# A change to a kernel

A Trainium2 kernel in Tile. Each change is traced through the code before it is run; then its result is given, and at the end why.

## The kernel

This version passes the check below.

~~~python
from contextlib import ExitStack
import concourse.bass as bass
import concourse.tile as tile
from concourse import mybir
from concourse.masks import make_identity
from concourse._compat import with_exitstack
F32 = mybir.dt.float32
BF16 = mybir.dt.bfloat16
F16 = mybir.dt.float16
I32 = mybir.dt.int32
U8 = mybir.dt.uint8
AF = mybir.ActivationFunctionType
ALU = mybir.AluOpType
AX = mybir.AxisListType
PSUM = bass.MemoryType.PSUM
DRAM = bass.MemoryType.DRAM
P = 128
EPS = 1e-5
BIG = float(2.0**100)
@with_exitstack
def tile_adaln_ffn(
    ctx: ExitStack,
    tc: tile.TileContext,
    x: bass.AP,
    bias: bass.AP,
    null_kv: bass.AP,
    mask: bass.AP,
    g_in: bass.AP,
    null_bias: bass.AP,
    wq: bass.AP,
    wkv: bass.AP,
    wo: bass.AP,
    g_out: bass.AP,
    norm_w: bass.AP,
    router_w: bass.AP,
    router_b: bass.AP,
    fc1: bass.AP,
    fc1_b: bass.AP,
    fc2: bass.AP,
    fc2_b: bass.AP,
    out: bass.AP,
):
    nc = tc.nc
    B, N, D = x.shape
    H = 2 * bias.shape[0]
    DH = null_kv.shape[1]
    E, _, F = fc1.shape
    NT = B * N
    TT = NT // P
    CAP = NT // E
    DC = D // P
    FC = F // P
    QB = N // P
    HP = H // 2
    NC = P // E
    CR = TT // NC
    G = CAP // P
    scale = DH ** -0.5
    assert 2 * DH == P and DC == QB == G == 4 and N == D == CAP == 512
    ext = [P * (q + 1) for q in range(QB)]
    off = [sum(ext[:q]) for q in range(QB)]
    SW = off[-1] + ext[-1]
    PB = 3 * (QB - 1) + QB
    toff = [sum(QB - k for k in range(kb)) for kb in range(QB)]
    TB = SW // P
    SQ = 32
    SN = P // SQ
    x_t = x.rearrange("b n d -> (b n) d")
    out_t = out.rearrange("b n d -> (b n) d")
    dram = ctx.enter_context(tc.tile_pool(name="dram", bufs=1, space=DRAM))
    table = dram.tile([NT, D], F32, name="table")
    gtab = dram.tile([NT, E], F32, name="gtab")
    ctab = dram.tile([E * TT, P], F32, name="ctab")
    keep = ctx.enter_context(tc.tile_pool(name="keep", bufs=1))
    ident = keep.tile([P, P], F32, name="ident")
    make_identity(nc, ident)
    lt = keep.tile([P, E, TT], F32, name="lt")
    ones = keep.tile([P, P], F32, name="ones")
    nc.vector.memset(ones, 1.0)
    same = keep.tile([P, P], F32, name="same")
    same_v = same.rearrange("p (e c) -> p e c", c=NC)
    nc.gpsimd.affine_select(
        out=same_v, in_=ones.rearrange("p (e c) -> p e c", c=NC), pattern=[[-NC, E], [0, NC]],
        compare_op=ALU.is_ge, fill=0.0, base=0, channel_multiplier=1,
    )
    nc.gpsimd.affine_select(
        out=same_v, in_=same_v, pattern=[[NC, E], [0, NC]],
        compare_op=ALU.is_ge, fill=0.0, base=NC - 1, channel_multiplier=-1,
    )
    ahead_of = keep.tile([P, P], F32, name="ahead_of")
    nc.gpsimd.affine_select(
        out=ahead_of, in_=same, pattern=[[1, P]], compare_op=ALU.is_ge, fill=0.0,
        base=-1, channel_multiplier=-1,
    )
    same16 = keep.tile([P, P], F16, name="same16")
    nc.vector.tensor_copy(same16, same)
    ahead16 = keep.tile([P, P], F16, name="ahead16")
    nc.vector.tensor_copy(ahead16, ahead_of)
    bits = keep.tile([P, 31], I32, name="bits")
    for k in range(31):
        nc.vector.memset(bits[:, k : k + 1], 1 << k)
    class Pinned:
        def __init__(self, engine):
            self.engine = engine
        def __getattr__(self, name):
            made = getattr(self.engine, name)
            return lambda *args, **kwargs: tc.keep_in_program_order(made(*args, **kwargs))
    te, ve, se = Pinned(nc.tensor), Pinned(nc.vector), Pinned(nc.scalar)
    with ExitStack() as st:
        const = st.enter_context(tc.tile_pool(name="const", bufs=1))
        work = st.enter_context(tc.tile_pool(name="work", bufs=2))
        xnp = st.enter_context(tc.tile_pool(name="xnp", bufs=QB))
        small = st.enter_context(tc.tile_pool(name="small", bufs=4))
        seq = st.enter_context(tc.tile_pool(name="seq", bufs=2))
        biasp = st.enter_context(tc.tile_pool(name="biasp", bufs=2))
        probs = st.enter_context(tc.tile_pool(name="probs", bufs=2))
        probd = st.enter_context(tc.tile_pool(name="probd", bufs=1))
        probt = st.enter_context(tc.tile_pool(name="probt", bufs=1))
        qap = st.enter_context(tc.tile_pool(name="qap", bufs=2))
        outp = st.enter_context(tc.tile_pool(name="outp", bufs=2 * HP))
        ps_s = st.enter_context(tc.tile_pool(name="ps_s", bufs=4, space=PSUM))
        ps_t = st.enter_context(tc.tile_pool(name="ps_t", bufs=1, space=PSUM))
        ps_m = st.enter_context(tc.tile_pool(name="ps_m", bufs=3, space=PSUM))
        wkv_c = wkv.rearrange("(c p) n -> p c n", p=P)
        wvk_sb = const.tile([P, DC, 2 * DH], F32, name="wvk_sb")
        g_in_sb = const.tile([P, DC], F32, name="g_in_sb")
        wq_sb = const.tile([P, DC, H * DH], F32, name="wq_sb")
        nb_sb = const.tile([P, H], F32, name="nb_sb")
        nn_sb = const.tile([P, H], F32, name="nn_sb")
        vk_col = const.tile([P, 1], F32, name="vk_col")
        nv_col = const.tile([P, 1], F32, name="nv_col")
        wo_sb = const.tile([P, HP, D], F32, name="wo_sb")
        g_out_sb = const.tile([P, D], F32, name="g_out_sb")
        nw_sb = const.tile([P, D], F32, name="nw_sb")
        rw_sb = const.tile([P, DC, E], F32, name="rw_sb")
        rb_sb = const.tile([P, E], F32, name="rb_sb")
        nc.scalar.dma_start(out=g_in_sb, in_=g_in)
        for j in range(2):
            nc.scalar.dma_start(
                out=wvk_sb[:, :, j * DH : (j + 1) * DH], in_=wkv_c[:, :, (1 - j) * DH : (2 - j) * DH]
            )
            nc.scalar.dma_start(
                out=vk_col[j * DH : (j + 1) * DH, :],
                in_=null_kv[1 - j].rearrange("(d o) -> d o", o=1),
            )
        for c in range(DC):
            nc.scalar.dma_start(out=wq_sb[:, c, :], in_=wq[c * P : (c + 1) * P, :])
        nc.scalar.dma_start(out=nb_sb, in_=null_bias.partition_broadcast(P))
        for j in range(2):
            nc.scalar.dma_start(
                out=nv_col[j * DH : (j + 1) * DH, :], in_=null_kv[1].rearrange("(d o) -> d o", o=1)
            )
        nc.scalar.dma_start(out=wo_sb, in_=wo.rearrange("(c p) n -> p c n", p=P))
        nc.scalar.dma_start(out=g_out_sb, in_=g_out.partition_broadcast(P))
        nc.scalar.dma_start(out=nw_sb, in_=norm_w.partition_broadcast(P))
        nc.scalar.dma_start(out=rw_sb, in_=router_w.rearrange("(c p) e -> p c e", p=P))
        nc.scalar.dma_start(out=rb_sb, in_=router_b.partition_broadcast(P))
        mhalf = const.tile([P, 1], F32, name="mhalf")
        nc.vector.memset(mhalf, -0.5)
        one_sb = const.tile([P, P], BF16, name="one_sb")
        nc.vector.memset(one_sb, 0.0)
        for j in range(2):
            nc.vector.memset(one_sb[j * DH : j * DH + 1, :], 1.0)
        kms = []
        for i in range(2):
            km = const.tile([P, N], BF16, name=f"km{i}")
            nc.vector.memset(km, 0.0)
            kms.append(km)
        class Norm:
            def __init__(self, tag):
                self.tag = tag
            def column(self, name, n=1):
                return small.tile([P, n], F32, name=f"{self.tag}_{name}", tag=f"{self.tag}_{name}")
            def inv_sqrt(self, src, mul):
                t = self.column("t")
                ve.tensor_scalar(t, src, mul, EPS, ALU.mult, ALU.add)
                r = self.column("r")
                nc.gpsimd.tensor_tensor(r, t, mhalf, ALU.pow)
                return r
            def measure(self, src):
                self.src = src
                s6 = self.column("s6", nc.vector.BN_STATS_DIM)
                ve.bn_stats(s6, src)
                self.mv = self.column("mv", nc.vector.BN_AGGR_DIM)
                ve.bn_aggr(self.mv, s6)
                self.r = self.inv_sqrt(self.mv[:, 1:2], 1.0)
            def apply(self, dst):
                ve.tensor_scalar(dst, self.src, self.mv[:, 0:1], self.r, ALU.subtract, ALU.mult)
        def load_bias(p):
            bt = biasp.tile([P, 2, SW], F32, name=f"bias_{p}", tag="bias")
            nc.sync.dma_start(out=bt, in_=bias[p % HP])
            for q in range(QB):
                diag = bt[:, :, off[q] + ext[q] - P : off[q] + ext[q]]
                nc.gpsimd.affine_select(
                    out=diag, in_=diag, pattern=[[0, 2], [-1, P]],
                    compare_op=ALU.is_ge, fill=-BIG, base=0, channel_multiplier=1,
                )
            return bt
        class Sequence:
            def __init__(self, b):
                self.b = b
                self.xts, self.xns, self.ots, self.xfs, self.zs, self.zps = {}, {}, [], {}, {}, {}
            def load(self, t):
                b = self.b
                rows = slice(b * N + t * P, b * N + (t + 1) * P)
                xt = work.tile([P, D], F32, name=f"x_{b}_{t}", tag="x")
                nc.sync.dma_start(out=xt, in_=x_t[rows, :])
                nc.sync.dma_start(out=out_t[rows, :], in_=xt)
                self.xts[t] = xt
            def turn(self, t):
                if t == 0:
                    self.xnt = seq.tile([P, DC, N], F32, name=f"xnt_{self.b}", tag="xnt")
                tp = ps_t.tile([P, DC, P], F32, name=f"xtp_{self.b}_{t}", tag="t")
                for c in range(DC):
                    te.transpose(tp[:, c, :], self.xns[t][:, c * P : (c + 1) * P], ident)
                ve.tensor_tensor(
                    self.xnt[:, :, t * P : (t + 1) * P], tp,
                    g_in_sb.unsqueeze(2).to_broadcast([P, DC, P]), ALU.mult,
                )
            def mask(self):
                m8 = small.tile([DH + 1, N], U8, name=f"m8_{self.b}", tag="m8", bufs=1)
                self.km = kms[self.b % 2]
                for r in (0, DH):
                    nc.sync.dma_start(out=m8[r : r + 1, :], in_=mask[self.b : self.b + 1, :])
                for r in (0, DH):
                    ve.tensor_scalar(
                        self.km[r : r + 1, :], m8[r : r + 1, :], BIG, -BIG, ALU.mult, ALU.add
                    )
            def keys_values(self, i):
                if i == 0:
                    self.ka = seq.tile([P, N], F32, name=f"ka_{self.b}", tag="ka")
                    self.vt = seq.tile([DH, N], F32, name=f"vt_{self.b}", tag="vt")
                toks = slice(i * N // 2, (i + 1) * N // 2)
                kp = ps_m.tile([P, N // 2], F32, name=f"kp_{self.b}_{i}", tag="m")
                for c in range(DC):
                    te.matmul(
                        kp, wvk_sb[:, c, :], self.xnt[:, c, toks], start=(c == 0), stop=(c == DC - 1)
                    )
                se.activation(self.ka[DH:, toks], kp[DH:, :], AF.Identity, bias=vk_col[DH:, :])
                ve.tensor_scalar(self.vt[:, toks], kp[:DH, :], vk_col[:DH, :], None, ALU.add)
                nc.sync.dma_start(out=self.ka[:DH, toks], in_=self.ka[DH:, toks])
            def turn_values(self):
                tp = ps_t.tile([P, QB, DH], F32, name=f"vtp_{self.b}", tag="t")
                for t in range(QB):
                    te.transpose(tp[:, t, :], self.vt[:, t * P : (t + 1) * P], ident[:DH, :DH])
                self.vp = seq.tile([P, QB, DH], F32, name=f"vp_{self.b}", tag="vp")
                se.copy(self.vp, tp)
            def project(self, t, i):
                b = self.b
                if i == 0:
                    self.zs[t] = work.tile([P, D], F32, name=f"z_{b}_{t}", tag="z")
                cols = slice(i * D // 2, (i + 1) * D // 2)
                op = ps_m.tile([P, D // 2], F32, name=f"op_{b}_{t}_{i}", tag="m")
                for c in range(HP):
                    te.matmul(
                        op, self.ots[c][:, t * P : (t + 1) * P], wo_sb[:, c, cols],
                        start=(c == 0), stop=(c == HP - 1),
                    )
                    if c == HP // 2 - 1:
                        yield
                se.copy(self.zs[t][:, cols], op)
            def project_part(self, t, cs):
                b = self.b
                op = ps_m.tile([P, D], F32, name=f"opp_{b}_{t}_{cs[0]}", tag="m")
                for c in cs:
                    te.matmul(
                        op, self.ots[c][:, t * P : (t + 1) * P], wo_sb[:, c, :],
                        start=(c == cs[0]), stop=(c == cs[-1]),
                    )
                if cs[0] == 0:
                    self.zps[t] = xnp.tile([P, D], F32, name=f"zp_{b}_{t}", tag="xn")
                    se.copy(self.zps[t], op)
                else:
                    self.zs[t] = self.zps[t]
                    ve.tensor_tensor(self.zs[t], op, self.zps[t], ALU.add)
            def turn_router(self, t):
                b = self.b
                xf = self.xfs.pop(t)
                self.rp = ps_m.tile([P, DC, P], F32, name=f"xfp_{b}_{t}", tag="m")
                for c in range(DC):
                    te.transpose(self.rp[:, c, :], xf[:, c * P : (c + 1) * P], ident)
                self.xft = work.tile([P, DC, P], F32, name=f"xft_{b}_{t}", tag="xft")
                se.copy(self.xft, self.rp)
            def logits(self, t):
                lp = self.rp[:, 0, :E]
                for c in range(DC):
                    te.matmul(
                        lp, self.xft[:, c, :], rw_sb[:, c, :], start=(c == 0), stop=(c == DC - 1)
                    )
                ve.tensor_tensor(lt[:, :, self.b * QB + t], lp, rb_sb, ALU.add)
        class InNorm:
            def __init__(self, sq, t):
                self.sq, self.t, self.norm = sq, t, Norm("ln")
            def a(self):
                self.norm.measure(self.sq.xts.pop(self.t))
            def b(self):
                xn = xnp.tile([P, D], F32, name=f"xn_{self.sq.b}_{self.t}", tag="xn")
                self.norm.apply(xn)
                self.sq.xns[self.t] = xn
            def c(self):
                pass
            d = c
        class OutNorm:
            def __init__(self, sq, t):
                self.sq, self.t, self.norm = sq, t, Norm("lo")
            def a(self):
                self.z = self.sq.zs.pop(self.t)
                self.norm.measure(self.z)
            def b(self, tail=False):
                self.norm.apply(self.z)
                (nc.vector if tail else nc.gpsimd).tensor_tensor(self.z, self.z, g_out_sb, ALU.mult)
            def c(self):
                sq, t = self.sq, self.t
                self.xf = work.tile([P, D], F32, name=f"xf_{sq.b}_{t}", tag="xf")
                ss = small.tile([P, 1], F32, name=f"ss_{sq.b}_{t}", tag="ss")
                se.activation(self.xf, self.z, AF.Square, accum_out=ss)
                self.rr = Norm("rms").inv_sqrt(ss, 1.0 / D)
            def d(self):
                sq, t = self.sq, self.t
                ve.scalar_tensor_tensor(self.xf, self.z, self.rr, nw_sb, ALU.mult, ALU.mult)
                row = sq.b * N + t * P
                nc.sync.dma_start(out=table[row : row + P, :], in_=self.xf)
                sq.xfs[t] = self.xf
        class Pair:
            def __init__(self, sq, hp):
                self.sq, self.hp = sq, hp
                self.name = f"{sq.b}_{hp}"
                self.sps = {}
            def queries(self):
                qp = ps_m.tile([P, N], F32, name=f"qp_{self.name}", tag="m")
                for c in range(DC):
                    te.matmul(
                        qp, wq_sb[:, c, self.hp * P : (self.hp + 1) * P], self.sq.xnt[:, c, :],
                        start=(c == 0), stop=(c == DC - 1),
                    )
                    if c == DC // 2 - 1:
                        yield
                self.qa = qap.tile([P, N], F32, name=f"qa_{self.name}", tag="qa")
                se.activation(self.qa, qp, AF.Copy, scale=scale)
            def scores(self, *blocks):
                sq = self.sq
                sps = [
                    ps_s.tile([P, N], F32, name=f"sp_{self.name}_{j}_{blocks[0]}", tag="s")
                    for j in range(2)
                ]
                halves = [slice(j * DH, (j + 1) * DH) for j in range(2)]
                at = 0
                for q in blocks:
                    w = ext[q]
                    for j in range(2):
                        te.matmul(
                            sps[j][:, at : at + w], one_sb[halves[j], :], sq.km[halves[j], :w],
                            start=True, stop=False,
                        )
                    for j in range(2):
                        te.matmul(
                            sps[j][:, at : at + w], self.qa[halves[j], q * P : (q + 1) * P],
                            sq.ka[halves[j], :w], start=False, stop=True,
                        )
                    self.sps[q] = [sps[j][:, at : at + w] for j in range(2)]
                    at += w
            def reduce(self, q, bias_t):
                if q == QB - 1:
                    self.pt = probs.tile([P, 2, PB, P], F32, name=f"p_{self.name}", tag="p")
                    self.nm = small.tile([P, 2, QB], F32, name=f"nm_{self.name}", tag="nm")
                    self.sm = small.tile([P, 2, QB], F32, name=f"sm_{self.name}", tag="sm")
                def blocks(a):
                    return a.rearrange("p (k c) -> p k c", c=P)
                for j in range(2):
                    h = 2 * self.hp + j
                    ve.tensor_tensor_reduce(
                        out=self.row(j, q), in0=blocks(self.sps[q][j]),
                        in1=blocks(bias_t[:, j, off[q] : off[q] + ext[q]]),
                        scale=-1.0, scalar=nn_sb[:, h : h + 1], op0=ALU.add, op1=ALU.min,
                        accum_out=self.nm[:, j, q : q + 1],
                    )
            def row(self, j, q):
                return self.pt[:, j, q : q + 3 * q + 1 : 3, :]
            def exps(self, q):
                for j in range(2):
                    cols = self.row(j, q)
                    se.activation(
                        cols, cols, AF.Exp, bias=self.nm[:, j, q : q + 1], scale=-1.0,
                        accum_out=self.sm[:, j, q : q + 1],
                    )
            def sums(self):
                hp = self.hp
                ne = small.tile([P, 2, QB], F32, name=f"ne_{self.name}", tag="ne")
                ve.tensor_tensor(
                    ne, self.nm, nb_sb[:, 2 * hp : 2 * hp + 2].unsqueeze(2).to_broadcast([P, 2, QB]),
                    ALU.add,
                )
                se.activation(ne, ne, AF.Exp)
                ve.tensor_tensor(self.sm, self.sm, ne, ALU.add)
                self.rs = small.tile([P, 2, QB], F32, name=f"rs_{self.name}", tag="rs")
                ve.reciprocal(self.rs, self.sm)
            def normalize(self, *qs):
                for q in qs:
                    for j in range(2):
                        cols, r = self.row(j, q), self.rs[:, j, q : q + 1]
                        if q > 1:
                            se.activation(cols, cols, AF.Copy, scale=r)
                        else:
                            ve.tensor_scalar_mul(cols, cols, r)
            def turn(self):
                sq = probd.tile([P, SN, 2, TB, SQ], F32, name=f"sq_{self.name}", tag="sq")
                self.ptt = probt.tile([P, SN, 2, TB, SQ], F32, name=f"pt_{self.name}", tag="pt")
                for at, to, n in ((0, 0, 7), (8, 7, 2), (12, 9, 1)):
                    for j in range(2):
                        ve.transpose(
                            sq[:, :, j, to : to + n, :].rearrange("p b n i -> p n b i"),
                            self.pt[:, j, at : at + n, :].rearrange("p n (b i) -> p n b i", i=SQ),
                        )
                for a in range(SN):
                    for b in range(SN):
                        nc.sync.dma_start(
                            out=self.ptt[b * SQ : (b + 1) * SQ, a], in_=sq[a * SQ : (a + 1) * SQ, b]
                        )
            def turn_last(self):
                self.ptt = probt.tile([P, SN, 2, TB, SQ], F32, name=f"pt_{self.name}", tag="pt")
                for j in range(2):
                    for i, kbs in enumerate(((0,), (1,), (2, 3))):
                        todo = [(kb, q) for kb in kbs for q in range(kb, QB)]
                        pool, tag = ((ps_t, "t"), (ps_s, "s"))[i % 2]
                        tp = pool.tile([P, len(todo), P], F32, name=f"tp_{j}_{i}", tag=tag)
                        for n, (kb, q) in enumerate(todo):
                            te.transpose(tp[:, n, :], self.pt[:, j, 3 * kb + q, :], ident)
                        to = toff[kbs[0]]
                        dst = self.ptt[:, :, j, to : to + len(todo), :].rearrange("p a n i -> p n a i")
                        src = tp.rearrange("p n (a i) -> p n a i", i=SQ)
                        if i % 2 == 0:
                            se.copy(dst, src)
                        else:
                            ve.tensor_copy(dst, src)
            def attend(self):
                ap = ps_m.tile([P, N], F32, name=f"ap_{self.name}", tag="m")
                for kb in range(QB):
                    for j in range(2):
                        te.matmul(
                            ap[j * DH : (j + 1) * DH, kb * P :], self.sq.vp[:, kb, :],
                            self.ptt[:, :, j, toff[kb] : toff[kb] + QB - kb, :].rearrange(
                                "p a n i -> p n a i"
                            ),
                            start=(kb == 0), stop=(kb == QB - 1),
                        )
                ot = outp.tile([P, N], F32, name=f"ot_{self.name}", tag="ot")
                se.activation(ot, ap, AF.Identity, bias=nv_col)
                self.sq.ots.append(ot)
        def steps(*parts):
            for part in parts:
                if hasattr(part, "__next__"):
                    yield from part
                else:
                    part()
                yield
        def some(todo, n=None):
            while n is None or n > 0:
                if next(todo, todo) is todo:
                    return
                n = None if n is None else n - 1
        seqs = {b: Sequence(b) for b in range(B)}
        end = B - 1
        halves, norms, routes, first, ins, loads = {}, {}, {}, {}, {}, {}
        early = HP - 3
        for b in range(B):
            at = b * HP
            if b:
                beside = (
                    {1: (0,), 2: (1,), 3: (2,), 4: (3,), 5: (4, 5), 6: (6,), 7: (7,)} if b < end
                    else {1: (0, 1), 2: (2, 3), 3: (4, 5), 4: (6, 7)}
                )
                for k, hs in beside.items():
                    halves[at + k] = [(b - 1, h) for h in hs]
                for t, k in enumerate((3, 5, 6, 8) if b < end else (2, 3, 4, 5)):
                    norms[at + k] = (b - 1, t)
                for t, k in enumerate((4, 6, 7, 10) if b < end else (3, 4, 5, 6)):
                    routes[at + k] = (b - 1, t)
            if b + 1 <= end:
                ts, ks, v = ((0, 1, 2, 3), (2, 4), 5) if b else ((1, 2, 3, 4), (3, 5), 6)
                for t, k in enumerate(ts):
                    first.setdefault(at + k, []).append(lambda b=b, t=t: seqs[b + 1].turn(t))
                for i, k in enumerate(ks):
                    first.setdefault(at + k, []).append(lambda b=b, i=i: seqs[b + 1].keys_values(i))
                first.setdefault(at + v, []).append(lambda b=b: seqs[b + 1].turn_values())
                first.setdefault(at + 4, []).append(lambda b=b: seqs[b + 1].mask())
            if b + 2 <= end:
                for t, k in enumerate((1, 2, 4, 7) if b else (4, 5, 6, 7)):
                    ins[at + k] = [(b + 2, t)]
        ins[0], ins[1] = [(1, 0), (1, 1)], [(1, 2), (1, 3)]
        for p, tiles in ins.items():
            loads.setdefault(max(p - 2, -1), []).extend(tiles)
        for t in range(QB):
            seqs[0].load(t)
        biases = {0: load_bias(0)}
        ve.tensor_scalar_mul(vk_col, vk_col, -1.0)
        ve.tensor_scalar_mul(nn_sb, nb_sb, -1.0)
        seqs[0].mask()
        for pair in ((0, 1), (2, 3)):
            begun = [InNorm(seqs[0], t) for t in pair]
            for n in begun:
                n.a()
            for n in begun:
                n.b()
        for t in range(QB):
            seqs[0].turn(t)
        for i in range(2):
            seqs[0].keys_values(i)
        seqs[0].turn_values()
        ahead = Pair(seqs[0], 0)
        some(ahead.queries())
        for b, t in loads.get(-1, ()):
            seqs[b].load(t)
        now, behind, turned = None, None, None
        for p in range(B * HP + 1):
            b, hp = divmod(p, HP)
            now, ahead = ahead, None
            if p + 1 < B * HP:
                biases[p + 1] = load_bias(p + 1)
                ahead = Pair(seqs[(p + 1) // HP], (p + 1) % HP)
            for c, t in loads.get(p, ()):
                seqs[c].load(t)
            bt = biases.pop(p, None)
            chains = [InNorm(seqs[c], t) for c, t in ins.get(p, ())]
            if p in norms:
                chains.append(OutNorm(seqs[norms[p][0]], norms[p][1]))
            second = steps(*[seqs[c].project(*divmod(h, 2)) for c, h in halves.get(p, ())])
            asked = ahead.queries() if ahead else steps()
            if now:
                now.scores(3)
                now.scores(2, 0)
                now.reduce(3, bt)
                now.exps(3)
            if turned:
                turned.attend()
            if now:
                now.reduce(2, bt)
                now.reduce(0, bt)
                now.exps(2)
                now.exps(0)
                if behind:
                    behind.turn()
            else:
                behind.turn_last()
            some(asked, 1)
            if now:
                now.scores(1)
            some(asked)
            for n in chains:
                n.a()
            if now:
                now.reduce(1, bt)
                now.exps(1)
            for n in chains:
                n.b()
            if now:
                now.sums()
            if p in routes:
                seqs[routes[p][0]].turn_router(routes[p][1])
            some(second, 1)
            for part in first.get(p, ()):
                part()
            if now:
                now.normalize(3, 2, 1, 0)
            for n in chains:
                n.c()
            some(second, 2)
            if p in routes:
                seqs[routes[p][0]].logits(routes[p][1])
            some(second)
            for t in {HP - 2: (0,), HP - 1: (1,), HP: (2, 3)}.get(p - end * HP, ()):
                seqs[end].project_part(t, range(early))
            for n in chains:
                n.d()
            if not now:
                behind.attend()
            turned, behind = behind, now
        last = seqs[end]
        ve = nc.vector
        se = nc.scalar
        for t in range(QB):
            last.project_part(t, range(early, HP))
            n = OutNorm(last, t)
            n.a()
            n.b(tail=True)
            n.c()
            n.d()
        for t in range(QB):
            last.turn_router(t)
            last.logits(t)
    wp1 = ctx.enter_context(tc.tile_pool(name="wp1", bufs=4))
    wp2 = ctx.enter_context(tc.tile_pool(name="wp2", bufs=6))
    rt = ctx.enter_context(tc.tile_pool(name="rt", bufs=1))
    FQ = 4
    FW = F // 2 // FQ
    def weights(e):
        w1, w2 = [], []
        for i in range(FQ):
            w = wp1.tile([P, DC, 2, FW], F32, name=f"w1_{e}_{i}", tag="w1")
            for h in range(2):
                at = h * F // 2 + i * FW
                nc.sync.dma_start(
                    out=w[:, :, h, :], in_=fc1[e, :, at : at + FW].rearrange("(c p) f -> p c f", p=P)
                )
            w1.append(w)
        for i in range(FQ):
            w = wp2.tile([P, FC // FQ, D], F32, name=f"w2_{e}_{i}", tag="w2")
            nc.sync.dma_start(
                out=w, in_=fc2[e, i * (F // FQ) : (i + 1) * (F // FQ), :].rearrange("(c p) d -> p c d", p=P)
            )
            w2.append(w)
        return w1, w2
    blk = rt.tile([P, E, G], F32, name="blk")
    ridx = rt.tile([P, E, G], I32, name="ridx")
    slot = rt.tile([P, G], F32, name="slot")
    nc.gpsimd.iota(slot, pattern=[[P, G]], base=0, channel_multiplier=1,
                   allow_small_or_imprecise_dtypes=True)
    e64 = rt.tile([P, E, G], F32, name="e64")
    nc.gpsimd.iota(e64, pattern=[[TT, E], [0, G]], base=0, channel_multiplier=0,
                   allow_small_or_imprecise_dtypes=True)
    b1_sb = rt.tile([P, E, FC], F32, name="b1_sb")
    nc.sync.dma_start(out=b1_sb, in_=fc1_b.rearrange("p (e c) -> p e c", e=E))
    sel = rt.tile([P, CR, P], F32, name="sel")
    gate = rt.tile([P, E, TT], F32, name="gate")
    first = weights(0)
    xg_p = ctx.enter_context(tc.tile_pool(name="xg_p", bufs=2))
    sp = ctx.enter_context(tc.tile_pool(name="sp", bufs=2))
    hid = ctx.enter_context(tc.tile_pool(name="hid", bufs=FC))
    yp = ctx.enter_context(tc.tile_pool(name="yp", bufs=3))
    te, ve = Pinned(nc.tensor), Pinned(nc.vector)
    def find(e):
        cg = sp.tile([P, G, P], F32, name=f"cg_{e}", tag="cg")
        for g in range(G):
            nc.gpsimd.indirect_dma_start(
                out=cg[:, g, :], out_offset=None, in_=ctab[:, :],
                in_offset=bass.IndirectOffsetOnAxis(ap=ridx[:, e, g : g + 1], axis=0),
            )
        return cg
    def fetch(e, cg):
        ve.tensor_tensor(cg, cg, slot.unsqueeze(2).to_broadcast([P, G, P]), ALU.is_le)
        wi = sp.tile([P, G], F32, name=f"wi_{e}", tag="wi")
        ve.tensor_reduce(wi, cg, AX.X, ALU.add)
        tok = sp.tile([P, G], I32, name=f"tok_{e}", tag="tok", bufs=3)
        ve.scalar_tensor_tensor(tok, blk[:, e, :], float(P), wi, ALU.mult, ALU.add)
        xg = xg_p.tile([P, G, D], F32, name=f"xg_{e}", tag="xg")
        for g in range(G):
            nc.gpsimd.indirect_dma_start(
                out=xg[:, g, :], out_offset=None, in_=table[:, :],
                in_offset=bass.IndirectOffsetOnAxis(ap=tok[:, g : g + 1], axis=0),
            )
        return tok, xg
    with ExitStack() as st:
        big = st.enter_context(tc.tile_pool(name="big", bufs=1))
        sm = st.enter_context(tc.tile_pool(name="sm", bufs=2))
        ps_c = st.enter_context(tc.tile_pool(name="ps_c", bufs=2, space=PSUM))
        ps_w = st.enter_context(tc.tile_pool(name="ps_w", bufs=2, space=PSUM))
        CN = CR * P
        l2 = big.tile([P, CR, P], F32, name="l2")
        lt_v = lt.rearrange("p e (c r) -> p (e c) r", r=CR)
        for i in range(CR // 4):
            tp = ps_w.tile([P, 4, P], F32, name=f"ltp_{i}", tag="w")
            for r in range(4):
                nc.tensor.transpose(tp[:, r, :], lt_v[:, :, 4 * i + r], ident)
            if i % 2 == 0:
                nc.scalar.copy(l2[:, 4 * i : 4 * i + 4, :], tp)
            else:
                nc.vector.tensor_copy(l2[:, 4 * i : 4 * i + 4, :], tp)
        l2 = l2.rearrange("p r i -> p (r i)")
        def count(flags, than, op, red):
            nc.vector.tensor_scalar(flags, l2, than, None, op, ALU.add, accum_out=red)
        gt = sel.rearrange("p r i -> p (r i)")
        cand = None
        for k in range(31, -1, -1):
            red = sm.tile([P, 1], F16, name=f"red_{k}", tag="red")
            count(gt, 0.0 if cand is None else cand.bitcast(F32), ALU.is_ge, red)
            cnt = ps_c.tile([P, 1], F32, name=f"cnt_{k}", tag="cnt")
            nc.tensor.matmul(cnt, same16, red, start=True, stop=True)
            nxt = sm.tile([P, 1], I32, name=f"cand_{k}", tag="cand", bufs=3)
            if cand is None:
                nc.vector.tensor_scalar(nxt, cnt, float(CAP), -1.0, ALU.is_lt, ALU.mult)
                nc.vector.tensor_tensor(nxt, nxt, bits[:, 30:31], ALU.bitwise_xor)
            else:
                if k > 0:
                    up = sm.tile([P, 1], I32, name=f"up_{k}", tag="up")
                    nc.vector.tensor_tensor(up, cand, bits[:, k - 1 : k], ALU.bitwise_xor)
                else:
                    up = cand
                back = sm.tile([P, 1], I32, name=f"back_{k}", tag="back")
                nc.vector.tensor_scalar(
                    back, cnt, float(CAP), float(1 << k), ALU.is_lt, ALU.mult
                )
                nc.vector.tensor_tensor(nxt, up, back, ALU.bitwise_xor)
            cand = nxt
        thr = cand.bitcast(F32)
        eq = big.tile([P, CN], F32, name="eq")
        red2 = sm.tile([P, 2], F16, name="red2")
        count(gt, thr, ALU.is_gt, red2[:, 0:1])
        count(eq, thr, ALU.is_equal, red2[:, 1:2])
        offp = ps_c.tile([P, 3], F32, name="offp", tag="offp", bufs=1)
        nc.tensor.matmul(offp[:, 0:2], ahead16, red2, start=True, stop=True)
        nc.tensor.matmul(offp[:, 2:3], same16, red2[:, 0:1], start=True, stop=True)
        offs = sm.tile([P, 2], F32, name="offs")
        nc.vector.tensor_copy(offs, offp[:, 0:2])
        room = sm.tile([P, 1], F32, name="room")
        nc.vector.tensor_scalar(room, offp[:, 2:3], -1.0, float(CAP), ALU.mult, ALU.add)
        one_v = ones[:, 0:1].to_broadcast([P, CN])
        s_gt = l2
        ve.tensor_tensor_scan(s_gt, one_v, gt, 0.0, ALU.mult, ALU.add)
        s_eq = big.tile([P, CN], F32, name="s_eq")
        ve.tensor_tensor_scan(s_eq, one_v, eq, 0.0, ALU.mult, ALU.add)
        upto = big.tile([P, CR, P], F32, name="upto")
        upto_f = upto.rearrange("p r i -> p (r i)")
        ve.tensor_scalar(upto_f, s_eq, offs[:, 1:2], room, ALU.add, ALU.min)
        ve.scalar_tensor_tensor(upto_f, s_gt, offs[:, 0:1], upto_f, ALU.add, ALU.add)
        ctab_v = ctab.rearrange("(p r) i -> p (r i)", r=CR)
        nc.sync.dma_start(out=ctab_v[0:NC, :], in_=upto_f[0:NC, :])
        nc.scalar.dma_start(out=ctab_v[NC:, :], in_=upto_f[NC:, :])
        spread = l2.rearrange("p (i r) -> p i r", r=CR)
        def tile_ends(es):
            n = es.stop - es.start
            rows = slice(es.start * NC, es.stop * NC)
            ve.tensor_tensor(
                spread[:, rows, :], ident[:, rows].unsqueeze(2).to_broadcast([P, n * NC, CR]),
                upto[:, :, P - 1].unsqueeze(1).to_broadcast([P, n * NC, CR]), ALU.mult,
            )
            ends = ps_w.tile([P, n, TT], F32, name=f"ends_{es.start}", tag="w")
            te.matmul(
                ends, ones, spread[:, rows, :].rearrange("p (e c) r -> p e (c r)", c=NC),
                start=True, stop=True,
            )
            return ends
        def slot_tiles(e, ends):
            flags = hid.tile([P, G, TT], F32, name=f"flags_{e}", tag="h")
            ve.tensor_tensor(
                flags, ends.unsqueeze(1).to_broadcast([P, G, TT]),
                slot.unsqueeze(2).to_broadcast([P, G, TT]), ALU.is_le,
            )
            ve.tensor_reduce(blk[:, e, :], flags, AX.X, ALU.add)
            ve.tensor_tensor(ridx[:, e, :], blk[:, e, :], e64[:, e, :], ALU.add)
        slot_tiles(0, tile_ends(slice(0, 1))[:, 0, :])
        cg = find(0)
        groups = []
        for es in (slice(1, E // 2), slice(E // 2, E)):
            ends = tile_ends(es)
            kept = yp.tile([P, es.stop - es.start, TT], F32, name=f"kept_{es.start}", tag="y")
            nc.scalar.copy(kept, ends)
            groups.append((es, kept))
        ve.tensor_scalar(s_eq, s_eq, offs[:, 1:2], room, ALU.add, ALU.is_le)
        ve.tensor_tensor(eq, eq, s_eq, ALU.mult)
        ve.tensor_tensor(gt, gt, eq, ALU.add)
        slot_tiles(1, groups[0][1][:, 0, :])
        here = fetch(0, cg)
    xe_p = ctx.enter_context(tc.tile_pool(name="xe_p", bufs=1))
    up = ctx.enter_context(tc.tile_pool(name="up", bufs=2))
    ps_x = ctx.enter_context(tc.tile_pool(name="ps_x", bufs=1, space=PSUM))
    ps_a = ctx.enter_context(tc.tile_pool(name="ps_a", bufs=2, space=PSUM))
    ps_r = ctx.enter_context(tc.tile_pool(name="ps_r", bufs=3, space=PSUM))
    def other_slot_tiles(i):
        es, kept = groups[i]
        for g in range(G):
            flags = sp.tile([P, es.stop - es.start, TT], F32, name=f"flags_{i}_{g}", tag="cg")
            ve.tensor_scalar(flags, kept, slot[:, g : g + 1], None, ALU.is_le)
            ve.tensor_reduce(blk[:, es, g], flags, AX.X, ALU.add)
        ve.tensor_tensor(ridx[:, es, :], blk[:, es, :], e64[:, es, :], ALU.add)
    def over_e(a):
        return a.unsqueeze(1).to_broadcast([P, E, TT])
    def shares():
        top = sp.tile([P, TT], F32, name="top", bufs=1)
        ve.tensor_reduce(top, lt.rearrange("p e t -> p t e"), AX.X, ALU.max)
        ve.tensor_tensor(gate, lt, over_e(top), ALU.subtract)
        nc.scalar.activation(gate, gate, AF.Exp)
        yield
        gate_v = gate.rearrange("p e (c r) -> p r (e c)", r=CR)
        for i in range(CR // 4):
            tp = ps_x.tile([P, 4, P], F32, name=f"selp_{i}", tag="x")
            for r in range(4):
                te.transpose(tp[:, r, :], sel[:, 4 * i + r, :], ident)
            part = gate_v[:, 4 * i : 4 * i + 4, :]
            ve.tensor_tensor(part, part, tp, ALU.mult)
        yield
        gs = sp.tile([P, TT], F32, name="gs", bufs=1)
        ve.tensor_reduce(gs, gate.rearrange("p e t -> p t e"), AX.X, ALU.add)
        none = sp.tile([P, TT], F32, name="none", bufs=1)
        ve.tensor_scalar(none, gs, 0.0, None, ALU.is_equal)
        ve.tensor_tensor(gs, gs, none, ALU.add)
        ve.reciprocal(gs, gs)
        share = sp.tile([P, TT, E], F32, name="share", bufs=1)
        ve.tensor_tensor(share.rearrange("p t e -> p e t"), gate, over_e(gs), ALU.mult)
        nc.gpsimd.dma_start(out=gtab.rearrange("(t p) e -> p t e", p=P), in_=share)
        yield
    HC, HD, HT = FC // 2, DC // 2, CAP // 2
    class Expert:
        def __init__(self, e, ws):
            self.e = e
            self.w1, self.w2 = ws
            self.sums, self.hs = {}, {}
            self.b2 = sp.tile([P, D], F32, name=f"b2_{e}", tag="b2")
            nc.sync.dma_start(out=self.b2, in_=fc2_b[e].partition_broadcast(P))
        def turn(self, g):
            if g == 0:
                self.xe = xe_p.tile([P, DC, CAP], F32, name=f"xe_{self.e}", tag="xe")
            tp = ps_x.tile([P, DC, P], F32, name=f"xgp_{self.e}_{g}", tag="x")
            for c in range(DC):
                te.transpose(tp[:, c, :], self.xg[:, g, c * P : (c + 1) * P], ident)
            dst = self.xe[:, :, g * P : (g + 1) * P]
            if self.e == 0 and g % 2 == 1:
                nc.scalar.copy(dst, tp)
            else:
                ve.tensor_copy(dst, tp)
        def slot_sums(self):
            b = [[self.xe[:, i * HD : (i + 1) * HD, j * HT : (j + 1) * HT] for j in range(2)]
                 for i in range(2)]
            t = xe_p.tile([P, 4, HD, HT], F32, name=f"xt_{self.e}", tag="xt")
            t1, t2, t3, t4 = [t[:, i] for i in range(4)]
            ve.tensor_tensor(t1, b[0][1], b[0][0], ALU.subtract)
            ve.tensor_tensor(t2, b[1][1], t1, ALU.subtract)
            ve.tensor_tensor(t3, b[1][1], b[0][1], ALU.subtract)
            ve.tensor_tensor(t4, b[1][0], t2, ALU.subtract)
            self.b, self.t = b, (t1, t2, t3, t4)
        def weight_sums(self, i):
            w = self.w1[i]
            a = [[w[:, k * HD : (k + 1) * HD, h] for k in range(2)] for h in range(2)]
            t = wp1.tile([P, 4, HD, FW], F32, name=f"ws_{self.e}_{i}", tag="ws", bufs=3)
            s1, s2, s3, s4 = [t[:, i] for i in range(4)]
            ve.tensor_tensor(s1, a[1][0], a[1][1], ALU.add)
            ve.tensor_tensor(s2, s1, a[0][0], ALU.subtract)
            ve.tensor_tensor(s3, a[0][0], a[1][0], ALU.subtract)
            ve.tensor_tensor(s4, a[0][1], s2, ALU.subtract)
            self.sums[i] = a, (s1, s2, s3, s4)
        def first_layer(self, f):
            i, k = divmod(f, HC // FQ)
            a, (s1, s2, s3, s4) = self.sums[i]
            b, (t1, t2, t3, t4) = self.b, self.t
            cols = slice(k * P, (k + 1) * P)
            name = f"{self.e}_{f}"
            def product(out, w, x, start=True):
                for c in range(HD):
                    te.matmul(
                        out, w[:, c, cols], x[:, c, :],
                        start=start and c == 0, stop=(c == HD - 1), skip_group_check=not start,
                    )
            def bank(pool, tag):
                return pool.tile([P, HT], F32, name=f"{tag}_{name}_{len(self.hs)}", tag=tag)
            pa, pb, pc = bank(ps_a, "pa"), bank(ps_r, "r"), bank(ps_a, "pc")
            product(pa, a[0][0], b[0][0])
            product(pb, s2, t2)
            u2 = up.tile([P, HT], F32, name=f"u2_{name}", tag="u2")
            nc.scalar.copy(u2, pa)
            ve.tensor_tensor(u2, u2, pb, ALU.add)
            product(pc, s1, t1)
            pd = bank(ps_r, "r")
            product(pd, s3, t3)
            u3 = up.tile([P, HT], F32, name=f"u3_{name}", tag="u3")
            ve.tensor_tensor(u3, u2, pd, ALU.add)
            low = hid.tile([P, CAP], F32, name=f"h_{self.e}_{f}", tag="h")
            high = hid.tile([P, CAP], F32, name=f"h_{self.e}_{HC + f}", tag="h")
            ve.tensor_tensor(high[:, HT:], u3, pc, ALU.add)
            pe = bank(ps_r, "r")
            product(pe, a[1][1], t4)
            ve.tensor_tensor(high[:, :HT], u3, pe, ALU.add)
            product(pa, a[0][1], b[1][0], start=False)
            product(pc, s4, b[1][1], start=False)
            ve.tensor_tensor(low[:, HT:], u2, pc, ALU.add)
            lb, hb = [b1_sb[:, self.e, h * HC + f : h * HC + f + 1] for h in range(2)]
            nc.scalar.activation(high, high, AF.Gelu, bias=hb)
            nc.scalar.activation(low[:, :HT], pa, AF.Gelu, bias=lb)
            nc.scalar.activation(low[:, HT:], low[:, HT:], AF.Gelu, bias=lb)
            self.hs[f], self.hs[HC + f] = low, high
        def second_layer(self, g, between=None):
            py = ps_r.tile([P, D], F32, name=f"py_{self.e}_{g}", tag="r")
            for f in range(FC):
                i, k = divmod(f, FC // FQ)
                te.matmul(
                    py, self.hs[f][:, g * P : (g + 1) * P], self.w2[i][:, k, :],
                    start=(f == 0), stop=(f == FC - 1),
                )
                if between and f == HC - 1:
                    between()
            y = yp.tile([P, D], F32, name=f"ye_{self.e}_{g}", tag="y")
            ve.tensor_tensor(y, py, self.b2, ALU.add)
            ve.tensor_scalar_mul(y, y, self.gg[:, g, self.e : self.e + 1])
            nc.gpsimd.indirect_dma_start(
                out=out_t, out_offset=bass.IndirectOffsetOnAxis(ap=self.tok[:, g : g + 1], axis=0),
                in_=y[:, :], in_offset=None, compute_op=ALU.add,
            )
    now = Expert(0, first)
    now.tok, now.xg = here
    now.weight_sums(0)
    for g in range(G):
        now.turn(g)
    now.slot_sums()
    share = shares()
    for e in range(E):
        nxt, todo = None, {}
        if e + 1 < E:
            cg = find(e + 1)
            nxt = Expert(e + 1, weights(e + 1))
        def next_tokens():
            if nxt:
                nxt.tok, nxt.xg = fetch(e + 1, cg)
        def gates():
            now.gg = sp.tile([P, G, E], F32, name=f"gg_{e}", tag="gg")
            for g in range(G):
                nc.gpsimd.indirect_dma_start(
                    out=now.gg[:, g, :], out_offset=None, in_=gtab[:, :],
                    in_offset=bass.IndirectOffsetOnAxis(ap=now.tok[:, g : g + 1], axis=0),
                )
        def sums(i):
            return lambda: now.weight_sums(i)
        def some_share():
            next(share)
        after = (
            {0: (sums(1),), 1: (some_share,), 2: (sums(2),), 3: (sums(3),), 4: (some_share,),
             5: (some_share, gates), 6: (next_tokens,)} if e == 0
            else {0: (gates,), 2: (sums(3),), 4: (next_tokens,)}
        )
        for f in range(HC):
            now.first_layer(f)
            for part in after.get(f, ()):
                part()
        for g in range(G):
            def beside():
                if e == 0 and g < 2:
                    other_slot_tiles(g)
                if nxt and g < G // 2:
                    nxt.turn(2 * g)
                elif nxt and g == G // 2:
                    nxt.slot_sums()
                if nxt and g > 0:
                    nxt.weight_sums(g - 1)
            now.second_layer(g, beside)
            if nxt and g < G // 2:
                nxt.turn(2 * g + 1)
        now = nxt
def kernel(**inputs):
    import numpy as np
    import concourse.bacc as bacc
    from concourse.bass_utils import run_bass_kernel_spmd as run
    def a(name):
        return np.asarray(inputs[name])
    E, F, D = a("L0_ffn_fc1_weight").shape
    bias = a("fside_16xSxS_0")
    bias = bias.reshape(bias.shape[0] // 2, 2, -1, P, bias.shape[2])
    bias = np.concatenate(
        [bias[:, :, q, :, : P * (q + 1)] for q in range(bias.shape[2])], axis=-1
    ).transpose(0, 2, 1, 3)
    given = [
        ("x", a("x")),
        ("bias", bias),
        ("null_kv", a("cond_64")),
        ("mask", a("mask_BxS_bk0")),
        ("g_in", a("L0_cond_g_in").reshape(-1, P).T),
        ("null_bias", a("L0_cond_null_attn_bias")),
        ("wq", a("L0_cond_Wq")),
        ("wkv", a("L0_cond_Wkv")),
        ("wo", a("L0_cond_Wo")),
        ("g_out", a("L0_cond_g_out")),
        ("norm_w", a("L0_ffn_norm_weight")),
        ("router_w", a("L0_ffn_router_weight").T),
        ("router_b", a("L0_ffn_router_bias")),
        ("fc1", a("L0_ffn_fc1_weight").transpose(0, 2, 1)),
        ("fc1_b", a("L0_ffn_fc1_bias").reshape(E * F // P, P).T),
        ("fc2", a("L0_ffn_fc2_weight").transpose(0, 2, 1)),
        ("fc2_b", a("L0_ffn_fc2_bias")),
    ]
    nc = bacc.Bacc("TRN2", target_bir_lowering=False, num_devices=1)
    arrays, args = {}, []
    for name, value in given:
        value = np.ascontiguousarray(value)
        arrays[f"in_{name}_dram"] = value
        args.append(
            nc.dram_tensor(
                f"in_{name}_dram", value.shape, mybir.dt.from_np(value.dtype), kind="ExternalInput"
            ).ap()
        )
    args.append(
        nc.dram_tensor("out_0_dram", a("x").shape, mybir.dt.float32, kind="ExternalOutput").ap()
    )
    with tile.TileContext(nc) as tc:
        tile_adaln_ffn(tc, *args)
    r = run(nc, [arrays], core_ids=[0])
    return r.results[0]["out_0_dram"]
~~~

## The check

Each version is built for the chip and then run in the instruction-level simulator with its race detector on. The run must end, and the outputs must be finite and agree with the reference within bounds. A version can fail by a data race, a semaphore race, a deadlock, NaN or inf, wrong values, a read of memory that it has not written, or a refusal by the build. The simulator fills memory that was never written with NaN and refuses most reads of bytes that still belong to an earlier tile. Tile gives a tile its slot at its first write; tiles of one tag take their slots in the order in which the code first writes them, while other ready work may be reordered; a deadlock over slots is found when the kernel is built.

## Change 1, to the kernel above

~~~diff
--- before.py
+++ after.py
@@ -403,18 +403,20 @@
                         else:
                             ve.tensor_scalar_mul(cols, cols, r)
             def turn(self):
-                sq = probd.tile([P, SN, 2, TB, SQ], F32, name=f"sq_{self.name}", tag="sq")
-                self.ptt = probt.tile([P, SN, 2, TB, SQ], F32, name=f"pt_{self.name}", tag="pt")
+                self.squares = probd.tile([P, SN, 2, TB, SQ], F32, name=f"sq_{self.name}", tag="sq")
                 for at, to, n in ((0, 0, 7), (8, 7, 2), (12, 9, 1)):
                     for j in range(2):
                         ve.transpose(
-                            sq[:, :, j, to : to + n, :].rearrange("p b n i -> p n b i"),
+                            self.squares[:, :, j, to : to + n, :].rearrange("p b n i -> p n b i"),
                             self.pt[:, j, at : at + n, :].rearrange("p n (b i) -> p n b i", i=SQ),
                         )
+            def move(self):
+                self.ptt = probt.tile([P, SN, 2, TB, SQ], F32, name=f"pt_{self.name}", tag="pt")
                 for a in range(SN):
                     for b in range(SN):
                         nc.sync.dma_start(
-                            out=self.ptt[b * SQ : (b + 1) * SQ, a], in_=sq[a * SQ : (a + 1) * SQ, b]
+                            out=self.ptt[b * SQ : (b + 1) * SQ, a],
+                            in_=self.squares[a * SQ : (a + 1) * SQ, b],
                         )
             def turn_last(self):
                 self.ptt = probt.tile([P, SN, 2, TB, SQ], F32, name=f"pt_{self.name}", tag="pt")
@@ -530,20 +532,21 @@
                 now.scores(2, 0)
                 now.reduce(3, bt)
                 now.exps(3)
-            if turned:
-                turned.attend()
-            if now:
                 now.reduce(2, bt)
                 now.reduce(0, bt)
                 now.exps(2)
                 now.exps(0)
                 if behind:
                     behind.turn()
-            else:
-                behind.turn_last()
             some(asked, 1)
             if now:
                 now.scores(1)
+            if turned:
+                turned.attend()
+            if now and behind:
+                behind.move()
+            if not now:
+                behind.turn_last()
             some(asked)
             for n in chains:
                 n.a()
~~~

### Trace

1. Hunks in order.
- Hunk 1a: `turn` now keeps the `probd` tile (tag `sq`, bufs=1) as `self.squares` and only issues the six `ve.transpose` calls.
- Hunk 1b: new `move` allocates `self.ptt` (`probt`, tag `pt`, bufs=1) and issues the 16 SBUF-to-SBUF DMAs on `nc.sync`. Shapes and indices are unchanged.
- Hunk 2a: `turned.attend()` moves from after `now.exps(3)` to after `now.scores(1)`. It touches `ps_m` (tag `m`, bufs=3), `ptt`, `vp` (`seq`, bufs=2) and `outp` (tag `ot`).
- Hunk 2b: `behind.move()` follows `attend`. `behind.turn_last()` moves after `attend`, under `if not now`.

2. Is every `ptt` written before it is read, under the new names? `turned, behind = behind, now` makes behind the pair p-1 and turned the pair p-2 at trip p.
- p=0: both are None, so nothing runs.
- p=1: `behind.turn()` writes squares of pair 0. `turned` is None. `behind.move()` writes ptt of pair 0.
- p=2: turn(1), then attend(0) reads ptt(0), written at p=1, then move(1).
- Last trip, p=B·HP, `now` is None: attend(p-2) reads the ptt moved at p-1, `turn_last` writes ptt(p-1), and `behind.attend()` at the end reads it.

`turn` runs under `if now` and `if behind`, and `move` under `if now and behind`, so every `move` has a `squares`. The chain is complete.

3. Can the single `pt` slot deadlock? ptt(p-1) takes the slot at the first DMA of move(p-1). It needs ptt(p-2) released, and the last readers of ptt(p-2) are the matmuls of attend(p-2), written just before. Those matmuls need `vp`, ptt(p-2) and an `m` slot. None of these depends on move(p-1), provided the `m` slot is free (step 5). In the last trip `turn_last` follows attend(p-2) on TensorE, and its copies into ptt wait only on those earlier matmuls. No cycle exists there.

4. Can the single `sq` slot deadlock? squares(p-1), written by `ve.transpose` at trip p, needs move(p-2) complete. Move(p-2) was issued at trip p-1 and waits on attend(p-3), also of trip p-1. Everything it waits on comes earlier in program order, so VectorE stalls at most.

5. Does tag `m` with 3 slots hold, now that `ap` is allocated while `qp` is open? The order in trip p is as follows.
- `some(asked, 1)` starts `queries()`, allocates `qp`, and issues c=0,1 up to `if c == DC // 2 - 1: yield`.
- `now.scores(1)` uses `ps_s`.
- `attend` allocates `ap`.
- `some(asked)` finishes c=2,3 and evacuates with `se.activation(self.qa, qp, ...)`.

So `qp` and `ap` are live together, which is two slots. The third could be held by a tile left from trip p-1. Apart from earlier `qp` and `ap` tiles, each such tile is checked:
- `op` of `project` is drained by `some(second)` and copied by `se.copy`.
- `rp` is last read in `logits`, in the same trip as `turn_router`.
- `kp` and `opp` are evacuated inside their own functions.

Every earlier `m` tile has its readers before `qp` in program order, so each is released without a later instruction. While `qp` and `ap` are open, at most two tiles are needed, against three slots.

6. Does the interleaving break an accumulation group? `qp` is [128, 512] fp32, 2 KiB per partition, one bank. `ap` has the same size and is another live tile, so it sits in another bank. The Trainium skill, "PSUM — Partial Sum Buffer", states that a first matmul clears the written bits only in the bank holding its output, on the quadrants it writes. The `start=True` of `ap` at kb=0 therefore leaves the bits of `qp` set, and c=2,3 still add. Inside `ap`, j=0 writes partitions 0-63 and j=1 writes 64-127, which are separate quadrants. kb=0 covers all 512 columns before kb=1..3 add onto columns 128:, 256: and 384:.

7. Is `vp` still the right tile when `attend` runs later? HP is likely at least 8, since the schedule keys reach 7 in `beside`. `turn_values` of b+1 runs at trip at+5 or at+6. It needs vp(b-1) released, and its last reader is attend of pair (b-1, HP-1) at trip at+1. `attend` stays in the same trip, so four trips of margin remain.

8. Is `self.sq.ots` filled before the projections index it? With HP=8, pair (b-1, 7) attends at trip at+1, and `halves[at + 1]` projects in that trip. `second` is a generator, first advanced at `some(second, 1)`, which comes after the new position of `attend`. Its first part reads c=0..3 and its rest reads c=4..7, and all eight exist by then. For the last sequence, `project_part(t, range(early))` at hp=HP-2 reads ots 0..HP-4. Pair HP-4 attends in that same trip, earlier in the body. The tail reads up to HP-1 after the final `behind.attend()`. No index runs ahead.

9. Do the `ot` slots suffice (bufs=2·HP)? The allocation of each `ot` stays in the same trip, and that of `turned.attend()` still precedes all projections of that trip. The set of live tiles at allocation is the one the trip had before, so the count is unchanged.

10. Do the `p` slots suffice (`probs`, bufs=2)? pt(p), written in `reduce(3)` at trip p, needs pt(p-2) released, and `turn` read it at trip p-1. `turn_last` reads pt(p-1), normalized in trip p-1, and no later `reduce` claims that slot. The timing of `turn` did not change.

11. Can in-order queues close a cycle?
- TensorE order in trip p is scores(3), scores(2,0), qp c=0,1, scores(1), attend, qp c=2,3. The pair of `s` tiles for scores(1) needs the two of scores(3) released by `reduce(3)`, which VectorE ran earlier.
- `qa` (bufs=2) for pair p+1 needs qa(p-1), last read in trip p-1.
- On `nc.sync`, move(p-1) waits on turn(p-1) and attend(p-2). Those depend on `load_bias`, x loads, the earlier `ka` and `mask` DMAs and move(p-2), all issued before it in program order. The `ka`, `mask` and `table` DMAs of trip p come after it and feed nothing it needs.
- `nc.sync` is not pinned, so its ready work may be reordered, and tiles of one tag keep their first-write order.
- On ScalarE, the `ot` activation now follows exps(2) and exps(0), whose inputs come earlier still.

Each dependency listed here points backwards, so none of them closes a loop.

12. Does `turn_last` find its PSUM tiles? It uses `ps_t` tag `t` (bufs=1) and `ps_s` tag `s`. In the last trip `asked` is empty and no scores are issued. The earlier `t` and `s` tiles have all their readers in previous trips, and each `tp` is evacuated at once by `se.copy` or `ve.tensor_copy`.

13. Space and legality: no pool, shape, dtype or engine changed, and no instruction was added or removed. Tile derives the waits between the transposes, the DMAs and the matmuls from tile access.

14. Weighing: no fault was found. The riskiest new access is the `ap` accumulation opened in the middle of the `qp` group. It is closed by `ps_m = ... bufs=3, space=PSUM`, which gives the two live tiles separate banks with every older `m` tile already drained. The second risk, the single `pt` slot, is closed by `turned.attend()` standing before `behind.move()` and `behind.turn_last()`. The version is expected to pass.

Verdict before the run: it passes the check (chance of passing: 92 in 100).

### Result

The version passed the check.

## Why change 1 passed

A near version deadlocked:

~~~text
DeadlockException: Deadlock detected!
Tile pt_15_7_19205 (needed by I-19211, InstTensorCopy from kernel.py::107) is waiting for a slot of tag 'pt' of pool 'probt' (bufs=1); all of that tag's slots are held by pt_15_6_19139.
Tile tp_0_2_19217 (needed by I-19218, InstMatmult from kernel.py::107) is waiting for a slot of tag 't' of pool 'ps_t' (bufs=1); all of that tag's slots are held by tp_0_0_19206.
If the tiles on a line above must be live at the same time, raise bufs= for their tag or give some of them another tag.
  line 977, in kernel: with tile.TileContext(nc) as tc:
~~~

From that version to this one:

~~~diff
--- before.py
+++ after.py
@@ -404,16 +404,18 @@
                             ve.tensor_scalar_mul(cols, cols, r)
             def turn(self):
-                sq = probd.tile([P, SN, 2, TB, SQ], F32, name=f"sq_{self.name}", tag="sq")
-                self.ptt = probt.tile([P, SN, 2, TB, SQ], F32, name=f"pt_{self.name}", tag="pt")
+                self.squares = probd.tile([P, SN, 2, TB, SQ], F32, name=f"sq_{self.name}", tag="sq")
                 for at, to, n in ((0, 0, 7), (8, 7, 2), (12, 9, 1)):
                     for j in range(2):
                         ve.transpose(
-                            sq[:, :, j, to : to + n, :].rearrange("p b n i -> p n b i"),
+                            self.squares[:, :, j, to : to + n, :].rearrange("p b n i -> p n b i"),
                             self.pt[:, j, at : at + n, :].rearrange("p n (b i) -> p n b i", i=SQ),
                         )
+            def move(self):
+                self.ptt = probt.tile([P, SN, 2, TB, SQ], F32, name=f"pt_{self.name}", tag="pt")
                 for a in range(SN):
                     for b in range(SN):
                         nc.sync.dma_start(
-                            out=self.ptt[b * SQ : (b + 1) * SQ, a], in_=sq[a * SQ : (a + 1) * SQ, b]
+                            out=self.ptt[b * SQ : (b + 1) * SQ, a],
+                            in_=self.squares[a * SQ : (a + 1) * SQ, b],
                         )
             def turn_last(self):
@@ -537,6 +539,4 @@
                 if behind:
                     behind.turn()
-            else:
-                behind.turn_last()
             some(asked, 1)
             if now:
@@ -544,4 +544,8 @@
             if turned:
                 turned.attend()
+            if now and behind:
+                behind.move()
+            if not now:
+                behind.turn_last()
             some(asked)
             for n in chains:
~~~

The weak spot is the last trip, where `now` is None. `probt` has `bufs=1` and `ps_t` has `bufs=1`, and `Pinned` keeps TensorE in program order. The deciding rule comes from the code and the message: a new `pt` tile gets the slot only after the readers of the old one, so those readers must not be queued behind work that waits for the slot.

In the near version `else: behind.turn_last()` stood ahead of the moved `turned.attend()`. pt_15_7 waited for pt_15_6, whose readers are the `attend` matmuls. I-19211, the `se.copy(dst, src)` out of tp_0_0 (the first write of pt_15_7 in the code, numbered right after tp_0_0_19206 and its four transposes), therefore could not run, and tp_0_0 kept the `t` slot. The transpose I-19218 into tp_0_2 waited for that slot, and `attend` sat behind it on TensorE. The build found this cycle, so no program existed.

The passing original was protected because `turned.attend()` came before `turn_last`. This version restores that order with `if not now: behind.turn_last()` placed after `turned.attend()`. The message names only the last two pairs; a version that moves `turn_last` alone was not run. The simulator pass settles nothing about the chip.

The trace in hindsight. Step 3 decided it: in the last trip `turn_last` follows attend(p-2) on TensorE, the order the near version lacked. One phrase there is false: the copies "wait only on those earlier matmuls". They also wait on their own `te.transpose` calls into `tp`, which precede them and add no cycle. Step 12 did not note that tp_0_0 and tp_0_2 share the one `t` slot, the link that closed the near version's cycle. Step 14 ranked the `ap`/`qp` interleaving first, while the near run points to the `pt` slot. Steps 7 and 8 rested on an unprinted shape, HP=8; the name pt_15_7 agrees with it. The pass settles the slot counts of steps 5 and 9.

To carry over. When the last reader of a `bufs=1` tile is moved later on an engine pinned to program order, check each path that first writes the next tile of that tag, the final-trip branch included. The reader must not be queued behind work that waits for that slot.
